# A change to a kernel

A Trainium2 kernel in Tile. Each change is traced through the code before it is run; then its result is given, and at the end why.

## The inputs

The reference program's inputs, by name, type and shape:

~~~text
x: float32 [4, 512, 512]
ctx_1024: float32 [4, 512, 256]
L0_xattn_Wq: float32 [128, 256]
L0_xattn_bq: float32 [128]
L0_xattn_Wk: float32 [128, 256]
L0_xattn_bk: float32 [128]
L0_ffn_ln1_w: float32 [512]
L0_ffn_ln2_w: float32 [512]
L0_ffn_wq: float32 [512, 2048]
L0_ffn_wk: float32 [512, 2048]
L0_ffn_wv: float32 [512, 2048]
L0_ffn_wo: float32 [2048, 512]
L0_ffn_gate_w: float32 [16, 512]
L0_ffn_eg_w: float32 [16, 352, 512]
L0_ffn_eu_w: float32 [16, 352, 512]
L0_ffn_ed_w: float32 [16, 512, 352]
L0_ffn_sg_w: float32 [704, 512]
L0_ffn_su_w: float32 [704, 512]
L0_ffn_sd_w: float32 [512, 704]
~~~

## The kernel

This version passes the check below. Parts that the changes do not touch are left out, as marked.

~~~python
import math
from contextlib import ExitStack
import concourse.bass as bass
import concourse.tile as tile
from concourse import mybir
from concourse.masks import make_identity
from concourse._compat import with_exitstack
F16 = mybir.dt.float16
F32 = mybir.dt.float32
I32 = mybir.dt.int32
U32 = mybir.dt.uint32
AF = mybir.ActivationFunctionType
ALU = mybir.AluOpType
AX = mybir.AxisListType
P = 128
B, S, D = 4, 512, 512
T = B * S
C = D // P
NT = S // P
CC = 256 // P
H, HD = 16, 128
G = 8
HG = H // G
GW = HG * HD
E, K, I = 16, 6, 352
SI = 704
G2 = 2 * I
IP = 3 * P
SR = SI - 5 * P
LB = T // P
CAP = 832
FB = CAP // P
HB = CAP - FB * P
CUTS = (0, FB // 2 * P, CAP)
CW = CAP - CUTS[1]
ON = 60
ROWS = E * T + 1
WS = 256.0
HS = 16.0
VS = 64.0
PS = 4096.0
GS = 8.0
LAG = 1
MLAG = 2
PSC = 1.0 / (HS * WS)
@with_exitstack
def xattn_moe_block_kernel(ctx: ExitStack, tc: tile.TileContext, x, ctxT, wqkx, bqk, ln1, ln2,
                           wqk, wv, wo, gate, ew0, ew1, ed, sgu, sd, out, stop=None):
    nc = tc.nc
    const = ctx.enter_context(tc.tile_pool(name="const", bufs=1))
    hpool = ctx.enter_context(tc.tile_pool(name="hpool", bufs=4))
    dram = ctx.enter_context(tc.tile_pool(name="dram", bufs=1, space=bass.MemoryType.DRAM))
    psum = ctx.enter_context(tc.tile_pool(name="psum", bufs=1, space=bass.MemoryType.PSUM))
    NB = dict(a=3, s=3, w=2)
    def bank(tag, name):
        return psum.tile([P, 512], F32, tag=tag, name=name, bufs=NB[tag])
    pin = tc.keep_in_program_order
    def split(hi, lo, src, scale):
        return (nc.scalar.activation(hi, src, AF.Copy, scale=scale),
                nc.vector.scalar_tensor_tensor(lo, src, scale, hi, ALU.mult, ALU.subtract))
    def split1(hi, lo, src, eng=nc.vector):
        nc.scalar.activation(hi, src, AF.Copy)
        eng.tensor_tensor(lo, src, hi, ALU.subtract)
    def mm3(o, terms, start=True, stop=True, hold=None):
        n = len(terms)
        for j, (lh, ll, rh, rl) in enumerate(terms):
            ins = nc.tensor.matmul(o, lh, rh, start=start and j == 0, stop=False)
            if hold and j == 0:
                after(ins, hold)
            nc.tensor.matmul(o, lh, rl, start=False, stop=False)
            ins = nc.tensor.matmul(o, ll, rh, start=False, stop=stop and j == n - 1)
        return ins
    def flip(o, i):
        return nc.sync.dma_start_transpose(out=o, in_=i)
    def after(ins, first):
        tc.add_manual_dep(ins.ins, first.ins.name,
                          mybir.DependencyInfo(mybir.DependencyClass.NoSync, mybir.DependencyReason.DATA),
                          reason="order on the queue")
    mhalf = const.tile([P, NT], F32, name="mhalf")
    nc.vector.memset(mhalf, -0.5)
    def rsqrt(o, v, eps):
        n = o.shape[1]
        nc.vector.tensor_scalar(o, v, eps, None, ALU.add)
        nc.gpsimd.tensor_tensor(o, o, mhalf[:, :n], ALU.pow)
    ident = const.tile([P, P], F32, name="ident")
    make_identity(nc, ident)
    tri = const.tile([P, P], F32, name="tri")
# ... lines 88 to 90 left out
    causal = const.tile([P, S], F32, name="causal")
    nc.vector.memset(causal, 0.0)
    nc.vector.tensor_scalar(causal[:, S - P:], tri, -1e9, None, ALU.mult)
    su = const.tile([P, P], F16, name="su")
    nc.vector.tensor_copy(su, tri)
    onesm = const.tile([P, P], F16, name="onesm")
    nc.vector.memset(onesm, 1.0)
    ioi = const.tile([P, E], I32, name="ioi")
    nc.gpsimd.iota(ioi, pattern=[[1, E]], base=0, channel_multiplier=0)
    ioe = const.tile([P, E], F32, name="ioe")
    nc.vector.tensor_copy(ioe, ioi)
    kp1 = const.tile([P, K], F32, name="kp1")
    nc.vector.tensor_scalar(kp1, ioe[:, :K], 1.0, None, ALU.add)
    ebase = const.tile([P, E], F32, name="ebase")
    nc.vector.tensor_scalar(ebase, ioe, float(T), 1.0, ALU.mult, ALU.add)
    iopi = const.tile([P, 1], I32, name="iopi")
    nc.gpsimd.iota(iopi, pattern=[[0, 1]], base=0, channel_multiplier=1)
    iop = const.tile([P, 1], F32, name="iop")
    nc.vector.tensor_copy(iop, iopi)
    hid_d = [dram.tile([P, NT, D], F32, name=f"hid_d{b}") for b in range(B)]
    x1_d = [dram.tile([P, NT, D], F32, name=f"x1_d{b}") for b in range(B)]
    wqk_d = [dram.tile([P, 2048], F16, name=f"wqk_d{h}") for h in range(H)]
    wv_d = [dram.tile([P, 8 * GW], F16, name=f"wv_d{g}") for g in range(G)]
    wo_d = [dram.tile([P, 2 * HG * D], F16, name=f"wo_d{g}") for g in range(G)]
    xs_d = dram.tile([ROWS, 2 * D], F16, name="xs_d")
    r_d = [dram.tile([P, NT, D], F32, name=f"r_d{b}") for b in range(B)]
    y_d = dram.tile([E * CAP + 1, D], F32, name="y_d")
    yo_d = dram.tile([ROWS, D], F32, name="yo_d")
    cw = const.tile([P, B * NT, K], F32, name="cw")
    tid = const.tile([P, B * NT, K], F32, name="tid")
    slot = const.tile([P, B * NT, K], F32, name="slot")
    slotu = const.tile([P, B * NT, K], U32, name="slotu")
    macc = const.tile([P, E], F16, name="macc0")
    nc.vector.memset(macc, 0.0)
    scat = []
    zz = {}
    hT = [None] * B
    h2T = [None] * B
    rctx = ctx.enter_context(ExitStack())
    rp = rctx.enter_context(tc.tile_pool(name="rp", bufs=1, reuse_waits="tile"))
    h2ps = {}
    bctx = ctx.enter_context(ExitStack())
    def bpool(name, bufs=2):
        return bctx.enter_context(tc.tile_pool(name=name, bufs=bufs, reuse_waits="tile"))
    actx = ctx.enter_context(ExitStack())
    ap_ = actx.enter_context(tc.tile_pool(name="ap", bufs=1, side="right", reuse_waits="tile"))
    at_ = actx.enter_context(tc.tile_pool(name="at", bufs=2, side="right", reuse_waits="tile"))
    asm = actx.enter_context(tc.tile_pool(name="asm", bufs=4, side="right", reuse_waits="tile"))
    stg = bpool("stg")
    wp = bpool("wp")
    wg = bpool("wg")
    hq = bpool("hq")
    vp = bpool("vp")
    he = bpool("he")
    ht = bpool("ht")
    bsm = bpool("bsm", 5)
    xp = bpool("xp")
    x2p = bpool("x2p", 1)
    def ctx_load(b):
        t = stg.tile([P, 1024], F32, tag="st", name="ct32").rearrange("p (c s) -> p c s", c=CC)
        nc.sync.dma_start(t, ctxT[b])
        return t
    ct0 = ctx_load(0)
    wx32 = at_.tile([P, 2 * CC * P], F32, tag="f", name="wx32")
    nc.sync.dma_start(wx32, wqkx.rearrange("p a c d -> p (a c d)"))
    wxp = ap_.tile([P, 2, 2 * CC * P], F16, name="wxp")
    split(wxp[:, 0], wxp[:, 1], wx32, WS)
    bx = ap_.tile([P, 2], F32, name="bx")
    nc.sync.dma_start(bx, bqk)
    ln1b = ap_.tile([P, D], F32, name="ln1b")
    early_st = {}
    def xattn(b):
        ct32 = ctx_load(b) if b else ct0
        xt = (ap_ if b else x2p).tile([P, NT, D], F32, tag="xt" if b else "x2", name=f"xt{b}")
        nc.sync.dma_start(xt, x[b].rearrange("(t p) d -> p t d", p=P))
        if b == 0:
            nc.sync.dma_start(ln1b, ln1.partition_broadcast(P))
            for nm, src in (("wqk0", wqk[0]), ("wv0", wv[0])):
                t = vp.tile([P, NT, 2, GW], F16, tag="vt", name=f"{nm}_st")
                early_st[nm] = t.rearrange("p t a d -> p (t a d)").bitcast(F32)
                nc.sync.dma_start(early_st[nm], src)
        ctp = ap_.tile([P, 2, CC, S], F16, name="ctp")
        for j, ins in enumerate(split(ctp[:, 0], ctp[:, 1], ct32, HS)):
            if b == 1:
                after(ins, zz["sm", 0][j])
        spare = dict(pm=[(he, "pe3"), (xp, "h2"), (he, "pe3"), (xp, "x1t")],
                     lx=[(wg, "wo")], pn=[(hq, "qk0"), (hq, "qk1")], lh=[(he, "pn3"), (rp, "h2p")])
        spare.update(hu=spare["pm"], qf=spare["pm"], hd=spare["lx"], hh=spare["lh"])
        used = {}
        def tmp(nm, dt):
            n = 1024 if dt is F16 else S
            if b:
                return at_.tile([P, n], dt, tag="h" if dt is F16 else "f", name=nm)
            i = used[nm] = used.get(nm, -1) + 1
            if nm in ("lx", "hd"):
                if i % 2 == 0:
                    used[nm, 0] = wg.tile([P, 1024], F32, tag="wo", name=nm)
                return used[nm, 0][:, i % 2 * S:(i % 2 + 1) * S]
            pool, tag = spare[nm][i % len(spare[nm])]
            return pool.tile([P, n], dt, tag=tag, name=nm, bufs={"h2": 1, "x1t": 1, "h2p": 4}.get(tag))
        def pair(t):
            return t, t[:, :S], t[:, S:]
        lnp, ptp = ((ap_ if b else ht).tile([P, 2 * C, S], F16, tag=nm if b else "pt", name=f"{nm}{b}")
                    for nm in ("lnp", "ptp"))
        rs = asm.tile([P, NT], F32, name="rs4", bufs=2)
        nb = asm.tile([P, NT], F32, name="nb4", bufs=2)
        def stats():
            mv = asm.tile([P, NT, 2], F32, name="mvs", bufs=2)
            for m in range(NT):
                st = asm.tile([P, 6], F32, name="st")
                ins = nc.vector.bn_stats(st, xt[:, m, :])
                if b == 1 and m == 0:
                    after(ins, zz["hh", 0])
                nc.vector.bn_aggr(mv[:, m, :], st)
            zz["rs", b] = nc.vector.tensor_scalar(rs, mv[:, :, 1], 1e-5, 1.0 / (WS * WS), ALU.add, ALU.mult)
            nc.gpsimd.tensor_tensor(rs, rs, mhalf, ALU.pow)
            nc.vector.scalar_tensor_tensor(nb, mv[:, :, 0], -1.0, rs, ALU.mult, ALU.mult)
        def layer_norm(m):
            lx = tmp("lx", F32)
            nc.gpsimd.tensor_scalar(lx, xt[:, m, :], rs[:, m:m + 1], nb[:, m:m + 1], ALU.mult, ALU.add)
            lh, hi, lo = pair(tmp("lh", F16))
            nc.scalar.activation(hi, xt[:, m, :], AF.Identity, bias=nb[:, m:m + 1], scale=rs[:, m:m + 1])
            (nc.gpsimd if b or m > 1 else nc.vector).tensor_tensor(lo, lx, hi, ALU.subtract)
            flip(lnp[:, :, m * P:(m + 1) * P], lh)
        if b == 0:
            stats()
# ... lines 217 to 219 left out
        for a in range(2):
            ps = bank("a", f"xq{b}_{a}")
            w0 = [a * CC * P + c * P for c in range(CC)]
            mm3(ps, [(wxp[:, 0, w0[c]:w0[c] + P], wxp[:, 1, w0[c]:w0[c] + P],
                      ctp[:, 0, c, :], ctp[:, 1, c, :]) for c in range(CC)],
                hold=zz["xm", 0, 3] if b == 1 and a >= 1 else None)
            t = ap_.tile([P, 2, S], F16, name=f"xqk{a}", bufs=2)
            qf = tmp("qf", F32)
            ins = nc.vector.tensor_scalar(qf, ps, PSC, bx[:, a:a + 1], ALU.mult, ALU.add)
            if b == 0:
                after(ins, zz["rs", 0])
            split1(t[:, 0], t[:, 1], qf)
            qk.append(t)
        if b == 0:
            after(nc.vector.tensor_scalar(ln1b, ln1b, HS, None, ALU.mult), zz["rs", 0])
        yield
        for m in range(NT):
            ml = slice(m * P, (m + 1) * P)
            if b:
                if m == 0:
                    stats()
                layer_norm(m)
# ... lines 242 to 244 left out
            nm = asm.tile([P, 1], F32, name="nm")
# ... lines 246 to 249 left out
            sm = asm.tile([P, 1], F32, name="sm")
            nc.scalar.activation(pm, ps, AF.Exp, bias=nm, accum_out=sm)
            rc = asm.tile([P, 1], F32, name="rc")
            nc.vector.reciprocal(rc, sm)
            nc.vector.tensor_scalar(rc, rc, PS, None, ALU.mult)
            pn, hi, lo = pair(tmp("pn", F16))
            zz["sm", b] = split(hi, lo, pm, rc)
            zz["ptp", b] = flip(ptp[:, :, ml], pn)
            yield
        hT[b] = hpool.tile([P, 2 * C, S], F16, tag="hT", name=f"hT{b}")
        for t in range(NT):
            ps = bank("w", f"xm{b}_{t}")
            tl = slice(t * P, (t + 1) * P)
            xv = xt[:, t, :]
            zz["xm", b, t] = mm3(ps, [(lnp[:, c, tl], lnp[:, C + c, tl], ptp[:, c], ptp[:, C + c]) for c in range(C)])
            nc.vector.scalar_tensor_tensor(xv, ps, 1.0 / (WS * PS), xv, ALU.mult, ALU.add)
            q = nc.gpsimd if b else nc.sync
            q.dma_start(x1_d[b][:, t, :], xv)
            st = asm.tile([P, 6], F32, name="st")
            nc.vector.bn_stats(st, xv)
            mv = asm.tile([P, 2], F32, name="mv")
            nc.vector.bn_aggr(mv, st)
            r2 = asm.tile([P, 2], F32, name="r2")
            nc.vector.tensor_scalar(r2[:, 0:1], mv[:, 1:2], 1e-5, None, ALU.add)
            nc.vector.tensor_scalar(r2[:, 1:2], mv[:, 1:2], 1.0 + 1e-6, 1e-11, ALU.mult, ALU.add)
            nc.gpsimd.tensor_tensor(r2, r2, mhalf[:, :2], ALU.pow)
# ... lines 276 to 278 left out
            nb = asm.tile([P, 1], F32, name="nb")
# ... lines 280 to 290 left out
    if stop == "A":
        for b in range(B):
            for _ in xattn(b):
                pass
        return
    bg = [xattn(b) for b in range(B)]
    def step(b, n=1):
        for _ in range(n):
            next(bg[b], None)
    step(0, 99)
    ln2b = const.tile([P, D], F32, name="ln2b")
    nc.sync.dma_start(ln2b, ln2.partition_broadcast(P))
    after(nc.vector.tensor_scalar(ln2b, ln2b, HS, None, ALU.mult), zz["sm", 0][1])
    zrow = xp.tile([1, D], F32, tag="x1t", name="zrow", bufs=1)
    nc.vector.memset(zrow, 0.0)
    nc.gpsimd.dma_start(y_d[0:1, :], zrow)
    nc.gpsimd.dma_start(yo_d[0:1, :], zrow)
    g32 = const.tile([P, C * E], F32, name="g32")
    nc.sync.dma_start(g32, gate)
    gtp = const.tile([P, 2, C, E], F16, name="gtp")
    gtf = gtp.rearrange("p a c e -> p a (c e)")
    for j, ins in enumerate(split(gtf[:, 0], gtf[:, 1], g32, WS)):
        after(ins, zz["sm", 0][j])
    step(1, 1 + 2 * NT)
    shx = {}
    def shared_pool():
        actx.close()
        sp = ctx.enter_context(tc.tile_pool(name="sp", bufs=1, side="right", reuse_waits="tile"))
        shx["p"] = ctx.enter_context(tc.tile_pool(name="ac0", bufs=1, side="right", reuse_waits="tile"))
        shw = shx["w"] = sp.tile([P, 2, C * 2 * SI], F16, name="shw")
        sdw = shx["d"] = sp.tile([P, 2, 6 * D], F16, name="sdw")
        for j in range(0, C * 2 * SI, 1024):
            pieces.append((shw[:, :, j:min(j + 1024, C * 2 * SI)], sgu[:, j:min(j + 1024, C * 2 * SI)]))
        for j in range(0, 6 * D, 1024):
            pieces.append((sdw[:, :, j:j + 1024], sd[:, j:j + 1024]))
    def fetch(b, pool, tag, n, src, scr, nm):
        w = pool.tile([P, 2, n], F16, tag=tag, name=f"{nm}_{b}")
        if b > 0:
            nc.gpsimd.dma_start(w.rearrange("p a n -> p (a n)"), scr)
            return w
        first = nm in early_st
        if first:
            st_ = early_st[nm]
        else:
            st_ = stg.tile([P, 1024], F32, tag="st", name=f"{nm}_st")
            ins = nc.sync.dma_start(st_[:, :n], src)
            if nm == "wqk1":
                after(ins, zz["hT", 0])
        for j, ins in enumerate(split(w[:, 0], w[:, 1], st_[:, :n], WS)):
            if first:
                after(ins, zz["sm", 0][j])
        ins = (nc.sync if nm == "wqk0" else nc.gpsimd).dma_start(scr, w.rearrange("p a n -> p (a n)"))
        if nm != "wqk0":
            zz["pad"] = ins
        if nm == "wqk0":
            after(ins, zz["ptp", 0])
        return w
    pieces = []
    loaded = []
    def shared_weights():
        if loaded:
            dst, st_ = loaded.pop()
            for ins in split(dst[:, 0], dst[:, 1], st_, WS):
                pin(ins)
            if not pieces:
                nc.vector.tensor_copy(dst[SR:, 0, D:], dst[:SR, 1, D:])
        if pieces:
            dst, src = pieces.pop(0)
            n = src.shape[1]
            st_ = stg.tile([P, 1024], F32, tag="st", name="shst")[:, :n]
            pin(nc.gpsimd.dma_start(st_, src))
            loaded.append((dst, st_))
    def scatter(n):
        while scat and n:
            tt, k = scat.pop(0)
            ins = nc.gpsimd.indirect_dma_start(
                out=xs_d, out_offset=bass.IndirectOffsetOnAxis(ap=slotu[:, tt, k:k + 1], axis=0),
                in_=h2ps[tt], in_offset=None)
            tc.declare_no_dep(ins.ins, group="scat", reason="the slots differ")
            tc.add_to_no_dep_group("scat", ins.ins)
            scats.append(ins)
            n -= 1
    scats = []
    def pad_rows(e):
        r = e * T + CAP + 1 - 3 * HB
        dst = xs_d[r:r + 3 * HB, :].rearrange("r d -> (r d)").rearrange("(p a n) -> p a n", p=P, a=2)
        src = causal[:, :S - P].bitcast(F16).unsqueeze(1).to_broadcast([P, 2, 2 * (S - P)])
        after(nc.gpsimd.dma_start(dst, src), zz["pad"])
    def route1(b, x2):
        ms = bsm.tile([P, NT], F32, name="rms")
        for t in range(NT):
            sq = xp.tile([P, D], F16, tag="h2", name="rsq", bufs=1)
            nc.scalar.activation(sq, x2[:, t, :], AF.Square, scale=1.0 / math.sqrt(D),
                                 accum_out=ms[:, t:t + 1])
        rr = bsm.tile([P, NT], F32, name="rrs")
        rsqrt(rr, ms, 1e-6)
        h2T[b] = hpool.tile([P, 2 * C, S], F16, tag="hT", name=f"h2T{b}")
        for t in range(NT):
            tt = b * NT + t
            tl = slice(t * P, (t + 1) * P)
            h2 = xp.tile([P, D], F32, tag="h2", name="h2", bufs=1)
            nc.vector.scalar_tensor_tensor(h2, x2[:, t, :], rr[:, t:t + 1], ln2b, ALU.mult, ALU.mult)
            h2p = h2ps[tt] = rp.tile([P, 2 * D], F16, tag="h2p", name="h2p", bufs=4)
            split1(h2p[:, :D], h2p[:, D:], h2, nc.vector if b == B - 1 else nc.gpsimd)
            zz["flip"] = flip(h2T[b][:, :, tl], h2p)
            x1t = xp.tile([P, D], F32, tag="x1t", name="x1t", bufs=1)
            nc.gpsimd.dma_start(x1t, x1_d[b][:, t, :])
            nc.gpsimd.tensor_tensor(x1t, x1t, x2[:, t, :], ALU.add)
            nc.gpsimd.dma_start(r_d[b][:, t, :], x1t)
    def route2(b):
        lg = bank("s", f"lg{b}")
        for t in range(NT):
            tl = slice(t * P, (t + 1) * P)
            n = 0
            for c in range(C):
                for a in range(2):
                    for e in range(2):
                        nc.tensor.matmul(lg[:, t * E:(t + 1) * E], h2T[b][:, a * C + c, tl], gtp[:, e, c, :],
                                         start=n == 0, stop=n == 15)
                        n += 1
        bs = slice(b * NT, (b + 1) * NT)
        lgv = lg[:, :NT * E].rearrange("p (t e) -> p t e", e=E)
        mx = rp.tile([P, NT], F32, name="gmx", bufs=1)
        nc.vector.tensor_reduce(mx, lgv, AX.X, ALU.max)
        pr = rp.tile([P, NT, E], F32, name="gpr", bufs=1)
        nc.vector.tensor_tensor(pr, lgv, mx.unsqueeze(2).to_broadcast([P, NT, E]), ALU.subtract)
        nc.scalar.activation(pr, pr, AF.Exp, scale=PSC)
        sm = rp.tile([P, NT], F32, name="gsm", bufs=1)
        nc.vector.tensor_reduce(sm, pr, AX.X, ALU.add)
        rc = rp.tile([P, NT], F32, name="grc", bufs=1)
        nc.vector.reciprocal(rc, sm)
        nc.vector.tensor_tensor(pr, pr, rc.unsqueeze(2).to_broadcast([P, NT, E]), ALU.mult)
        v8 = rp.tile([P, NT, 8], F32, name="v8", bufs=1)
        i8 = rp.tile([P, NT, 8], U32, name="i8", bufs=1)
        for t in range(NT):
            nc.vector.max(v8[:, t, :], pr[:, t, :])
            nc.vector.max_index(i8[:, t, :], v8[:, t, :], pr[:, t, :])
        sv = rp.tile([P, NT], F32, name="gsv", bufs=1)
        nc.vector.tensor_reduce(sv, v8[:, :, :K], AX.X, ALU.add)
        rv = rp.tile([P, NT], F32, name="grv", bufs=1)
        nc.vector.reciprocal(rv, sv)
        ix = rp.tile([P, NT, K], F32, name="ix", bufs=1)
        nc.vector.tensor_copy(ix, i8[:, :, :K])
        oh = rp.tile([P, NT * K, E], F32, name="oh", bufs=1)
        nc.vector.tensor_tensor(
            oh, ix.rearrange("p t k -> p (t k)").unsqueeze(2).to_broadcast([P, NT * K, E]),
            ioe.unsqueeze(1).to_broadcast([P, NT * K, E]), ALU.is_equal)
        mf = rp.tile([P, NT, E], F32, name="mf", bufs=1)
        nc.vector.tensor_reduce(mf, oh.rearrange("p (t k) e -> p t e k", k=K), AX.X, ALU.add)
        mm = rp.tile([P, NT, E], F16, name="mm", bufs=1)
        nc.vector.tensor_copy(mm, mf)
        cs = mf
        for sft in (1, 2, 4, 8):
            nx = rp.tile([P, NT, E], F32, name="rcs", bufs=2)
            nc.vector.tensor_copy(nx[:, :, :sft], cs[:, :, :sft])
            nc.gpsimd.tensor_tensor(nx[:, :, sft:], cs[:, :, sft:], cs[:, :, :E - sft], ALU.add)
            cs = nx
        nc.gpsimd.tensor_tensor(cs, cs, mf, ALU.mult)
        nc.gpsimd.tensor_tensor(pr, pr, rv.unsqueeze(2).to_broadcast([P, NT, E]), ALU.mult)
        zz[b] = oh, mm, cs, pr
    def route3(b):
        nonlocal macc
        oh, mm, cs, pr = zz[b]
        bs = slice(b * NT, (b + 1) * NT)
        rk = bank("s", f"rk{b}")
        for t in range(NT):
            o = rk[:, t * E:(t + 1) * E]
            nc.tensor.matmul(o, su, mm[:, t, :], start=True, stop=False)
            nc.tensor.matmul(o, onesm, macc, start=False, stop=True)
            m2 = const.tile([P, E], F16, name=f"macc{b}_{t}")
            nc.gpsimd.tensor_tensor(m2, macc, mm[:, t, :], ALU.add)
            macc = m2
        rb = rp.tile([P, NT, E], F32, name="rb", bufs=1)
        nc.vector.tensor_tensor(rb, rk[:, :NT * E].rearrange("p (t e) -> p t e", e=E),
                                ebase.unsqueeze(1).to_broadcast([P, NT, E]), ALU.add)
        o4 = oh.rearrange("p (t k) e -> p t k e", k=K)
        w4 = rp.tile([P, NT * K, E], F32, name="w4", bufs=1)
        for t in range(NT):
            nc.vector.tensor_tensor(o4[:, t], cs[:, t, :].unsqueeze(1).to_broadcast([P, K, E]),
                                    kp1.unsqueeze(2).to_broadcast([P, K, E]), ALU.is_equal)
        for dst, val in ((slot, rb), (cw, pr)):
            for t in range(NT):
                nc.gpsimd.tensor_tensor(w4[:, t * K:(t + 1) * K, :], o4[:, t],
                                        val[:, t, :].unsqueeze(1).to_broadcast([P, K, E]), ALU.mult)
            nc.vector.tensor_reduce(dst[:, bs, :].rearrange("p t k -> p (t k)"), w4, AX.X, ALU.add)
        nc.gpsimd.tensor_tensor(w4, oh, ioe.unsqueeze(1).to_broadcast([P, NT * K, E]), ALU.mult)
        nc.vector.tensor_reduce(tid[:, bs, :].rearrange("p t k -> p (t k)"), w4, AX.X, ALU.add)
        nc.vector.tensor_copy(slotu[:, bs, :], slot[:, bs, :])
        for t in range(NT):
            for k in range(K):
                scat.append((b * NT + t, k))
    x2s, vts, aos, qks, pts = {}, {}, {}, {}, {}
    def values(b, g):
        hb = hT[b]
        wvt = fetch(b, wg, "wv", C * GW, wv[g], wv_d[g], f"wv{g}").rearrange("p a (c d) -> p a c d", c=C)
        vt = vts[b, g] = vp.tile([P, NT, 2, GW], F16, tag="vt", name="vt")
        for t2 in range(0, NT, 2):
            if t2:
                yield
            ps = bank("a", f"v{b}_{g}_{t2}").rearrange("p (t d) -> p t d", t=2)
            for t in range(t2, t2 + 2):
                tl = slice(t * P, (t + 1) * P)
                mm3(ps[:, t - t2], [(hb[:, c, tl], hb[:, C + c, tl], wvt[:, 0, c], wvt[:, 1, c])
                                    for c in range(C)])
            split(vt[:, t2:t2 + 2, 0], vt[:, t2:t2 + 2, 1], ps, VS * PSC)
    def queries(b, h):
        hb = hT[b]
        wt = fetch(b, wp, "wqk", 1024, wqk[h], wqk_d[h], f"wqk{h}").rearrange("p l (a c d) -> p l a c d", a=2, c=C)
        qk = qks[b, h] = []
        pss = [bank("a", f"qk{b}_{h}_{a}") for a in range(2)]
        w = S // 2 if b == h == 0 else S
        for j in range(0, S, w):
            if j:
                yield
            for a in range(2):
                mm3(pss[a][:, j:j + w], [(wt[:, 0, a, c], wt[:, 1, a, c], hb[:, c, j:j + w], hb[:, C + c, j:j + w])
                                         for c in range(C)])
        for a, ps in enumerate(pss):
            t = hq.tile([P, 2, S], F16, tag=f"qk{a}", name=f"qkt{a}")
            split(t[:, 0], t[:, 1], ps, PSC * (4.0 / math.sqrt(HD) if a == 0 else 0.25))
            qk.append(t)
    def scores(b, h):
        qk = qks[b, h]
        pt = pts[b, h] = ht.tile([P, 2 * NT, S], F16, tag="pt", name="pt")
        for t in range(NT):
            w = (t + 1) * P
            tl = slice(t * P, w)
            if t == 2:
                ps = low
            else:
                ps = bank("s", f"sc{b}_{h}_{t}")
            if t == 0:
                low, ps = ps[:, P:], ps[:, :P]
            nc.tensor.matmul(ps[:, :w], qk[0][:, 0, tl], qk[1][:, 0, :w], start=True, stop=False)
            nc.tensor.matmul(ps[:, :w], qk[0][:, 0, tl], qk[1][:, 1, :w], start=False, stop=False)
            nc.tensor.matmul(ps[:, :w], qk[0][:, 1, tl], qk[1][:, 0, :w], start=False, stop=True)
            nm = bsm.tile([P, 1], F32, name="bnm")
            pe = he.tile([P, w], F32, tag=f"pe{t}", name=f"pe{t}")
            nc.vector.tensor_tensor_reduce(pe, ps[:, :w], causal[:, S - w:], -1.0, 3e38, ALU.add, ALU.min, nm)
            sm = bsm.tile([P, 1], F32, name="bsum")
            nc.scalar.activation(pe, pe, AF.Exp, bias=nm, scale=-1.0, accum_out=sm)
            rc = bsm.tile([P, 1], F32, name="brc")
            nc.vector.reciprocal(rc, sm)
            nc.vector.tensor_scalar(rc, rc, PS, None, ALU.mult)
            pn = he.tile([P, 2 * w], F16, tag=f"pn{t}", name=f"pn{t}")
            pv = pn.rearrange("p (k a q) -> p k a q", a=2, q=P)
            split(pv[:, :, 0], pv[:, :, 1], pe.rearrange("p (k q) -> p k q", q=P), rc)
            flip(pt[:, :2 * (t + 1), tl], pn)
    def attend(b, h):
        g, hh = divmod(h, HG)
        vt, pt = vts[b, g], pts[b, h]
        if hh == 0:
            aos[b, g] = vp.tile([P, HG, 2, S], F16, name="ao")
        ao = aos[b, g]
        pv = bank("w", f"av{b}_{h}")
        hl = slice(hh * HD, (hh + 1) * HD)
        for k in range(NT):
            mm3(pv[:, k * P:], [(vt[:, k, 0, hl], vt[:, k, 1, hl], pt[:, 2 * k, k * P:],
                                 pt[:, 2 * k + 1, k * P:])], start=k == 0, stop=k == NT - 1)
        split(ao[:, hh, 0], ao[:, hh, 1], pv, 1.0 / PS)
    def project(b, g):
        if g == 0:
            x2s[b] = x2p.tile([P, NT, D], F32, tag="x2", name="x2")
            nc.gpsimd.dma_start(x2s[b], hid_d[b])
        ao, x2 = aos[b, g], x2s[b]
        wot = fetch(b, wg, "wo", HG * D, wo[g], wo_d[g], f"wo{g}").rearrange("p a (c d) -> p a c d", c=HG)
        for t in range(NT):
            tl = slice(t * P, (t + 1) * P)
            ps = bank("w", f"wo{b}_{g}_{t}")
            mm3(ps, [(ao[:, j, 0, tl], ao[:, j, 1, tl], wot[:, 0, j], wot[:, 1, j]) for j in range(HG)])
            nc.vector.scalar_tensor_tensor(x2[:, t, :], ps, 1.0 / (VS * WS), x2[:, t, :], ALU.mult, ALU.add)
    accs = {}
    def residual(b):
        if b not in accs:
            pool = hpool if b else shx["p"]
            accs[b] = pool.tile([P, NT, D], F32, tag="hT", name=f"acc{b}")
            nc.sync.dma_start(accs[b], r_d[b])
        return accs[b]
    SH = S // 2
    def gate_up(b, half, hid, tmp):
        shw = shx["w"]
        cl = slice(half * SH, (half + 1) * SH)
        hs = hid().rearrange("p (i a s) -> p i a s", i=6, a=2)
        for ic in range(6):
            R = P if ic < 5 else SR
            def proj(ps, a):
                o0 = ic * 8 * P + a * C * P
                mm3(ps, [(shw[:, 0, o0 + c * P:o0 + (c + 1) * P], shw[:, 1, o0 + c * P:o0 + (c + 1) * P],
                          h2T[b][:, c, cl], h2T[b][:, C + c, cl]) for c in range(C)])
            t = tmp()
            sg, hf = t[:, :SH], t[:, SH:]
            pg = bank("a", f"sg{b}_{half}_{ic}")[:, :SH]
            proj(pg, 0)
            nc.scalar.activation(sg[:R], pg[:R], AF.Silu, scale=PSC)
            if ic < 5:
                pu = bank("w", f"su{b}_{half}_{ic}")[:, :SH]
                proj(pu, 1)
                nc.vector.scalar_tensor_tensor(hf[:R], pu, GS * PSC, sg[:R], ALU.mult, ALU.mult)
            else:
                nc.vector.tensor_scalar(hf[:R], pg[R:2 * R], GS * PSC, None, ALU.mult)
                nc.vector.tensor_tensor(hf[:R], hf[:R], sg[:R], ALU.mult)
            split1(hs[:R, ic, 0], hs[:R, ic, 1], hf[:R])
            if ic == 5:
                nc.scalar.activation(hs[R:2 * R, ic, 0], hf[:R], AF.Copy)
        return hs
    def store(tt, acc):
        nc.sync.dma_start(out[tt // NT, (tt % NT) * P:(tt % NT + 1) * P, :], acc)
# ... lines 598 to 608 left out
            if last:
                store(b * NT + t, acc[:, t])
    def early():
        return (lambda: ht.tile([P, 2 * NT, S], F16, tag="pt", name="hs0").rearrange("p k s -> p (k s)")[:, :12 * SH],
                lambda: stg.tile([P, 1024], F32, tag="st", name="sg0")[:, :2 * SH])
    NH = B * H
    ready = []
    for n in range(NH + LAG + 1):
        if n < NH:
            b, h = divmod(n, H)
            if h == 0:
                for j in range(1, b + 1):
                    step(j, 99)
                if b == B - 1:
                    shared_pool()
            parts = [queries(b, h)]
            if h % HG == 0:
                parts.append(values(b, h // HG))
            if n == 0:
                parts.reverse()
# ... lines 629 to 633 left out
        m = n - LAG
        if n == NH:
            hs0 = [gate_up(0, 0, *early())]
        if n == NH + 1:
            hs0.append(gate_up(0, 1, *early()))
        if ready:
            b, g = ready.pop()
            if g == 1:
                project(b, 0)
            if g:
                project(b, g)
            if g == G - 1:
                route1(b, x2s[b])
                if stop == "B":
                    nc.sync.dma_start(out[b].rearrange("(t p) d -> p t d", p=P), x2s[b])
        if n < NH:
            scores(*divmod(n, H))
        if 0 <= m < NH:
            b, h = divmod(m, H)
            attend(b, h)
            if h % HG == HG - 1:
                ready.append((b, h // HG))
        if m >= H:
            b, h = divmod(m - H, H)
            if h == 3:
                route2(b)
            elif h == 4:
                route3(b)
            scatter(2)
            shared_weights()
        if H // 2 <= n < H // 2 + E:
            pad_rows(n - H // 2)
        if n < NH:
            b, h = divmod(n, H)
            step(min(b + 1, B - 1), 2 if h < 10 else 1)
    if stop == "B":
        return
    for half in range(2):
        shared_down(0, half, hs0[half])
    bctx.close()
    st2 = ctx.enter_context(tc.tile_pool(name="st2", bufs=2, side="right", reuse_waits="tile"))
    def shared_up(b, half):
        return gate_up(b, half, lambda: st2.tile([P, 12 * SH], F16, name="hs"),
                       lambda: st2.tile([P, 2 * SH], F32, name="sgt"))
    def shared(b, half):
        shared_down(b, half, shared_up(b, half))
    route2(B - 1)
    route3(B - 1)
    scatter(B * NT * K)
    for half in range(2):
        shared(1, half)
    rctx.close()
    xin = ctx.enter_context(tc.tile_pool(name="xin", bufs=3, reuse_waits="tile"))
    mw = ctx.enter_context(tc.tile_pool(name="mw", bufs=2, reuse_waits="tile"))
    mp = ctx.enter_context(tc.tile_pool(name="mp", bufs=2, reuse_waits="tile"))
    ms1 = ctx.enter_context(tc.tile_pool(name="ms1", bufs=1, reuse_waits="tile"))
    GA = G2 - HB
    NA = C * GA
    def part(dsts, src, n, first=False):
        st_ = mw.tile([P, IP * 4], F32, tag="est", name="est", bufs=3)
        src(st_[:, :n])
        o = 0
        for hi, lo in dsts:
# ... lines 697 to 704 left out
    def weights(load, first=False):
        wt = mw.tile([P, 2, NA], F16, name="wt")
        wb = mw.tile([P, C, 2, HB], F16, name="wb")
        dt = mw.tile([P, 2, 3 * D], F16, name="dt")
        for j in range(2):
            cl, ca = slice(j * 2, j * 2 + 2), slice(j * 2 * GA, (j + 1) * 2 * GA)
            part([(wt[:, 0, ca], wt[:, 1, ca]), (wb[:, cl, 0], wb[:, cl, 1])],
                 lambda o, j=j: load(o, (ew0, ew1)[j]), 2 * G2, first)
        part([(dt[:, 0], dt[:, 1])], lambda o: load(o, ed), 3 * D, first)
        return wt, wb, dt
    def static_weights(e):
        def load(dst, src):
            nc.sync.dma_start(dst, src[e * P:(e + 1) * P, :])
        return weights(load, e == 0)
    cps = bank("s", "cnt")
    nc.tensor.matmul(cps[:, :E], onesm, macc, start=True, stop=True)
    cnt = ms1.tile([P, E], F32, name="cnt")
    nc.vector.tensor_copy(cnt, cps[:, :E])
    NL = LB - FB
    thr = ms1.tile([P, NL], F32, name="thr")
    nc.vector.tensor_scalar(thr, ioe[:, FB:], float(P), float(CAP), ALU.mult, ALU.max)
    gt = ms1.tile([P, E, NL], F32, name="gt")
    nc.vector.tensor_tensor(gt, cnt.unsqueeze(2).to_broadcast([P, E, NL]),
                            thr.unsqueeze(1).to_broadcast([P, E, NL]), ALU.is_gt)
    mt = ms1.tile([P, E], F32, name="mt")
    nc.vector.tensor_reduce(mt, gt, AX.X, ALU.add)
    cs = mt
    for sft in (1, 2, 4, 8):
        nx = ms1.tile([P, E], F32, name=f"cs{sft}")
# ... lines 734 to 736 left out
    tot = ms1.tile([1, 1], I32, name="tot")
    nc.vector.tensor_copy(tot, cs[0:1, E - 1:E])
    fl = ms1.tile([P, E], F32, name="fl")
    nc.vector.tensor_scalar(fl, cs, iop, None, ALU.is_le)
    ex = ms1.tile([P, 1], F32, name="ex")
    nc.vector.tensor_reduce(ex, fl, AX.X, ALU.add)
    nc.vector.tensor_tensor(fl, fl, mt, ALU.mult)
    eb = ms1.tile([P, 1], F32, name="eb")
    nc.vector.tensor_reduce(eb, fl, AX.X, ALU.add)
    ri = ms1.tile([P, 1], F32, name="ri")
    nc.vector.scalar_tensor_tensor(ri, ex, float(LB), iop, ALU.mult, ALU.add)
    nc.vector.tensor_tensor(ri, ri, eb, ALU.subtract)
    nc.vector.tensor_scalar(ri, ri, float(FB), float(E * LB - 1), ALU.add, ALU.min)
    nc.vector.tensor_scalar(ex, ex, float(E - 1), None, ALU.min)
    def spread(v, base, nm):
        dg = ms1.tile([P, P], F16, tag="dg", name=nm + "d")
        nc.vector.tensor_scalar(dg, ident, v, None, ALU.mult)
        wps = bank("s", nm + "p")
        nc.tensor.matmul(wps[:, :P], onesm, dg, start=True, stop=True)
        wf = ms1.tile([P, P], F32, tag="wf", name=nm + "f")
        nc.vector.tensor_scalar(wf, wps[:, :P], float(P), iop, ALU.mult, ALU.add)
        w = ms1.tile([P, P], U32, name=nm)
        nc.vector.tensor_scalar(w, wf, base, None, ALU.add)
        return w
    wix = spread(ex, 0.0, "wix")
    xix = spread(ri, 1.0, "xix")
    xts = {}
    def rows_in(e, h):
        lo, hi = CUTS[h], CUTS[h + 1]
        t = xts[e, h] = xin.tile([P, 2 * C, hi - lo], F16, tag="xT", name="xT")
        flip(t, xs_d[1 + e * T + lo:1 + e * T + hi, :])
# ... lines 768 to 773 left out
    rk, lt = (ms1.tile([P, B * NT * K], F32, name=nm) for nm in ("rkk", "rlt"))
    yru = ms1.tile([P, B * NT, K], U32, name="yru")
    yrc = ms1.tile([P, B * NT, K], U32, name="yrc")
    nc.vector.scalar_tensor_tensor(rk, tf, -float(T), sf, ALU.mult, ALU.add)
    nc.vector.tensor_scalar(lt, rk, float(CAP + 1), None, ALU.is_lt)
    nc.vector.scalar_tensor_tensor(rk, tf, float(CAP), rk, ALU.mult, ALU.add)
    nc.vector.tensor_tensor(rk, rk, lt, ALU.mult)
# ... lines 781 to 784 left out
    RI = (P, P, I - 2 * P)
    pend = []
    count = [0]
    def gate_up_rows(wt, wb, xT, w, half, tick=lambda: None):
# ... lines 789 to 791 left out
        hT = mp.tile([P, 3, 2 * CW], F16, name="hT_e")
        m = w - half
        def cut(ic, R, hf):
            nc.scalar.activation(hT[:R, ic, :w], hf, AF.Copy)
            nc.vector.tensor_tensor(hT[:R, ic, w + half:2 * w], hf[:, :m], hT[:R, ic, :m], ALU.subtract)
            if half:
                nc.vector.tensor_tensor(hT[:R, ic, w:w + half], hf[:, m:], hT[:R, ic, m:w], ALU.subtract)
        for ic in range(2):
            pg = bank("a", f"g{n}_{ic}")[:, :w]
            pu = bank("w", f"u{n}_{ic}")[:, :w]
            for ps, o in ((pg, 2 * ic * P), (pu, (2 * ic + 1) * P)):
                mm3(ps, [(wt[:, 0, c * GA + o:c * GA + o + P], wt[:, 1, c * GA + o:c * GA + o + P], xh[c], xl[c])
                         for c in range(C)])
            sg = mp.tile([P, CW], F32, name="sg")[:, :w]
            nc.scalar.activation(sg, pg, AF.Silu, scale=PSC)
            hf = mp.tile([P, CW], F32, name="hf")[:, :w]
# ... lines 808 to 811 left out
        pb = bank("w", f"u{n}_2")[:, :w]
        mm3(pa, [(wt[:, 0, c * GA + 4 * P:c * GA + 5 * P], wt[:, 1, c * GA + 4 * P:c * GA + 5 * P], xh[c], xl[c])
                 for c in range(C)])
        for c in range(C):
# ... lines 816 to 818 left out
        M, Q = P // 2, P // 4
        hf = mp.tile([P, CW], F32, name="hf")[:, :w]
        sa = mp.tile([P, CW], F32, name="sg")[:, :w]
        nc.scalar.activation(sa[M:], pa[:M], AF.Silu, scale=PSC)
        nc.vector.scalar_tensor_tensor(hf[:M], pa[M:], GS * PSC, sa[M:], ALU.mult, ALU.mult)
        sb = mp.tile([P, D], F32, tag="sb", name="sb")[:, :w]
# ... lines 825 to 829 left out
        tick()
        return hT
    def down_rows(dt, hT, lo, n, ll, put):
        ps = bank("s", f"y{lo}")
        yt = mp.tile([P, D], F32, name="yt")
# ... lines 835 to 838 left out
        else:
            for ic, R in enumerate(RI):
                for a in range(2):
                    nc.tensor.matmul(ps, hT[:R, ic, lo:lo + 2 * n], dt[:R, a, ic * D:(ic + 1) * D],
                                     start=ic == a == 0, stop=ic == 2 and a == 1)
            y2 = mp.tile([P, D], F32, tag="sb", name="y2")
            nc.scalar.activation(y2[:n], ps[n:], AF.Copy, scale=1.0 / (GS * WS))
            nc.vector.scalar_tensor_tensor(yt[:n], ps[:n], 1.0 / (GS * WS), y2[:n], ALU.mult, ALU.add)
        put(yt[:n])
    def flush(tick=lambda: None):
        while pend:
            down_rows(*pend.pop(0))
            tick()
    def expert(wd, e):
        wt, wb, dt = wd
        def put(r):
            return lambda yt: nc.sync.dma_start(y_d[r:r + yt.shape[0], :], yt)
        for h in range(2):
            w = CUTS[h + 1] - CUTS[h]
            half = w % P
            hT = gate_up_rows(wt, wb, xts.pop((e, h)), w, half, tick)
            flush(tick)
            for lo in range(0, w, P):
                pend.append((dt, hT, lo, min(P, w - lo), w + half + lo, put(1 + e * CAP + CUTS[h] + lo)))
            yield
    def extra(o):
        def load(dst, src):
            nc.gpsimd.indirect_dma_start(out=dst, out_offset=None, in_=src,
                                         in_offset=bass.IndirectOffsetOnAxis(ap=wix[:, o:o + 1], axis=0))
        wt, wb, dt = weights(load)
        xg = mp.tile([P, 2 * D], F16, name="xg", bufs=1)
        nc.gpsimd.indirect_dma_start(out=xg, out_offset=None, in_=xs_d,
                                     in_offset=bass.IndirectOffsetOnAxis(ap=xix[:, o:o + 1], axis=0))
        xT = xin.tile([P, 2 * C, P], F16, tag="xT", name="xTo")
        flip(xT, xg)
        hT = gate_up_rows(wt, wb, xT, P, 0)
        def put(yt):
            nc.gpsimd.indirect_dma_start(out=yo_d, out_offset=bass.IndirectOffsetOnAxis(ap=xix[:, o:o + 1], axis=0),
                                         in_=yt, in_offset=None)
        down_rows(dt, hT, 0, P, P, put)
    gathered = []
# ... lines 880 to 882 left out
    def place():
        i = ring["n"] % ring["w"]
        if i == 0:
            ring["t"] = ring["new"]()
        ring["n"] += 1
        return ring["t"][:, i]
    def lookahead(new, w, keep):
        ring.update(n=0, w=w, new=new, keep=keep)
    def gather():
        k, idx, src, tt = todo.pop(0)
        yg = place()
        nc.gpsimd.indirect_dma_start(out=yg, out_offset=None, in_=src,
                                     in_offset=bass.IndirectOffsetOnAxis(ap=idx[:, tt, k:k + 1], axis=0))
        gathered.append((k, tt, yg))
        add(ring["keep"])
    def add(keep):
        while len(gathered) > keep:
            k, tt, yg = gathered.pop(0)
            acc = residual(tt // NT)[:, tt % NT]
            pin(nc.vector.scalar_tensor_tensor(acc, yg, cw[:, tt, k:k + 1], acc, ALU.mult, ALU.add))
            if k == K - 1 and tt not in late:
                store(tt, acc)
    def gather_all(keep=None):
        while todo:
            gather()
        if keep is not None:
            add(keep)
    def want(k, idx, src, tts=range(B * NT)):
        todo.extend((k, idx, src, tt) for tt in tts)
    def tick():
        left = ring["steps"]
        ring["steps"] = max(left - 1, 1)
        for _ in range(-(-len(todo) // left)):
            gather()
    lookahead(lambda: st2.tile([P, 3, D], F32, tag="hs", name="yg"), 3, 4)
# ... lines 918 to 920 left out
        for h, _ in enumerate(expert(wd, e)):
# ... lines 922 to 930 left out
    lookahead(lambda: xin.tile([P, 3, D], F32, tag="xT", name="yg"), 3, 7)
# ... lines 932 to 948 left out
def _pc(a, n):
    return a.reshape(n, 128, -1).transpose(1, 0, 2)
# ... lines 951 to 981 left out
_OUTS = [((B, S, D), "float32")]
def kernel(**inputs):
# ... lines 984 to 990 left out
    for name, a in host_layout(inputs).items():
        arrays[f"in_{name}_dram"] = a
        args.append(nc.dram_tensor(f"in_{name}_dram", a.shape, _mybir.dt.from_np(a.dtype), kind="ExternalInput").ap())
    for i, (shape, dtype) in enumerate(_OUTS):
        dt = _mybir.dt.from_np(_np.dtype(dtype))
        args.append(nc.dram_tensor(f"out_{i}_dram", shape, dt, kind="ExternalOutput").ap())
# ... lines 997 to 1001 left out
~~~

## The check

Each version is built for the chip and then run in the instruction-level simulator with its race detector on. The run must end, and the outputs must be finite and agree with the reference within bounds. A version can fail by a data race, a semaphore race, a deadlock, NaN or inf, wrong values, a read of memory that it has not written, or a refusal by the build. The simulator fills memory that was never written with NaN and refuses most reads of bytes that still belong to an earlier tile. Tile gives a tile its slot at its first write; tiles of one tag take their slots in the order in which the code first writes them, while other ready work may be reordered; a deadlock over slots is found when the kernel is built.

## Change 1, to the kernel above

~~~diff
--- before.py
+++ after.py
@@ -120,7 +120,7 @@
     tid = const.tile([P, B * NT, K], F32, name="tid")
     slot = const.tile([P, B * NT, K], F32, name="slot")
     slotu = const.tile([P, B * NT, K], U32, name="slotu")
-    macc = const.tile([P, E], F16, name="macc0")
+    macc = const.tile([P, E], F16, tag="macc", name="macc0", bufs=3)
     nc.vector.memset(macc, 0.0)
     scat = []
     zz = {}
@@ -145,7 +145,7 @@
     ht = bpool("ht")
     bsm = bpool("bsm", 5)
     xp = bpool("xp")
-    x2p = bpool("x2p", 1)
+    x2p = bpool("x2p")
     def ctx_load(b):
         t = stg.tile([P, 1024], F32, tag="st", name="ct32").rearrange("p (c s) -> p c s", c=CC)
         nc.sync.dma_start(t, ctxT[b])
@@ -169,7 +169,7 @@
                 t = vp.tile([P, NT, 2, GW], F16, tag="vt", name=f"{nm}_st")
                 early_st[nm] = t.rearrange("p t a d -> p (t a d)").bitcast(F32)
                 nc.sync.dma_start(early_st[nm], src)
-        ctp = ap_.tile([P, 2, CC, S], F16, name="ctp")
+        ctp = ap_.tile([P, 2, CC, S], F16, tag="lnp", name="ctp")
         for j, ins in enumerate(split(ctp[:, 0], ctp[:, 1], ct32, HS)):
             if b == 1:
                 after(ins, zz["sm", 0][j])
@@ -190,8 +190,10 @@
             return pool.tile([P, n], dt, tag=tag, name=nm, bufs={"h2": 1, "x1t": 1, "h2p": 4}.get(tag))
         def pair(t):
             return t, t[:, :S], t[:, S:]
-        lnp, ptp = ((ap_ if b else ht).tile([P, 2 * C, S], F16, tag=nm if b else "pt", name=f"{nm}{b}")
-                    for nm in ("lnp", "ptp"))
+        def wide(nm):
+            return (ap_ if b else ht).tile([P, 2 * C, S], F16, tag=nm if b else "pt", name=f"{nm}{b}")
+        lnp = None if b else wide("lnp")
+        ptp = wide("ptp")
         rs = asm.tile([P, NT], F32, name="rs4", bufs=2)
         nb = asm.tile([P, NT], F32, name="nb4", bufs=2)
         def stats():
@@ -223,7 +225,7 @@
             mm3(ps, [(wxp[:, 0, w0[c]:w0[c] + P], wxp[:, 1, w0[c]:w0[c] + P],
                       ctp[:, 0, c, :], ctp[:, 1, c, :]) for c in range(CC)],
                 hold=zz["xm", 0, 3] if b == 1 and a >= 1 else None)
-            t = ap_.tile([P, 2, S], F16, name=f"xqk{a}", bufs=2)
+            t = ap_.tile([P, 2, S], F16, name=f"xqk{a}")
             qf = tmp("qf", F32)
             ins = nc.vector.tensor_scalar(qf, ps, PSC, bx[:, a:a + 1], ALU.mult, ALU.add)
             if b == 0:
@@ -232,6 +234,7 @@
             qk.append(t)
         if b == 0:
             after(nc.vector.tensor_scalar(ln1b, ln1b, HS, None, ALU.mult), zz["rs", 0])
+        lnp = lnp or wide("lnp")
         yield
         for m in range(NT):
             ml = slice(m * P, (m + 1) * P)
@@ -323,11 +326,17 @@
             pieces.append((shw[:, :, j:min(j + 1024, C * 2 * SI)], sgu[:, j:min(j + 1024, C * 2 * SI)]))
         for j in range(0, 6 * D, 1024):
             pieces.append((sdw[:, :, j:j + 1024], sd[:, j:j + 1024]))
-    def fetch(b, pool, tag, n, src, scr, nm):
+    held, partner, seen = {}, {}, set()
+    def fetch(b, g, pool, tag, n, src, scr, nm):
+        if held.get(nm, (None,))[0] == (b, g):
+            return held.pop(nm)[1]
         w = pool.tile([P, 2, n], F16, tag=tag, name=f"{nm}_{b}")
-        if b > 0:
+        if (b, g) in partner:
+            held[nm] = partner[b, g], w
+        if nm in seen:
             nc.gpsimd.dma_start(w.rearrange("p a n -> p (a n)"), scr)
             return w
+        seen.add(nm)
         first = nm in early_st
         if first:
             st_ = early_st[nm]
@@ -457,7 +466,7 @@
             o = rk[:, t * E:(t + 1) * E]
             nc.tensor.matmul(o, su, mm[:, t, :], start=True, stop=False)
             nc.tensor.matmul(o, onesm, macc, start=False, stop=True)
-            m2 = const.tile([P, E], F16, name=f"macc{b}_{t}")
+            m2 = const.tile([P, E], F16, tag="macc", name=f"macc{b}_{t}", bufs=3)
             nc.gpsimd.tensor_tensor(m2, macc, mm[:, t, :], ALU.add)
             macc = m2
         rb = rp.tile([P, NT, E], F32, name="rb", bufs=1)
@@ -482,7 +491,7 @@
     x2s, vts, aos, qks, pts = {}, {}, {}, {}, {}
     def values(b, g):
         hb = hT[b]
-        wvt = fetch(b, wg, "wv", C * GW, wv[g], wv_d[g], f"wv{g}").rearrange("p a (c d) -> p a c d", c=C)
+        wvt = fetch(b, g, wg, "wv", C * GW, wv[g], wv_d[g], f"wv{g}").rearrange("p a (c d) -> p a c d", c=C)
         vt = vts[b, g] = vp.tile([P, NT, 2, GW], F16, tag="vt", name="vt")
         for t2 in range(0, NT, 2):
             if t2:
@@ -495,7 +504,7 @@
             split(vt[:, t2:t2 + 2, 0], vt[:, t2:t2 + 2, 1], ps, VS * PSC)
     def queries(b, h):
         hb = hT[b]
-        wt = fetch(b, wp, "wqk", 1024, wqk[h], wqk_d[h], f"wqk{h}").rearrange("p l (a c d) -> p l a c d", a=2, c=C)
+        wt = fetch(b, h // HG, wp, "wqk", 1024, wqk[h], wqk_d[h], f"wqk{h}").rearrange("p l (a c d) -> p l a c d", a=2, c=C)
         qk = qks[b, h] = []
         pss = [bank("a", f"qk{b}_{h}_{a}") for a in range(2)]
         w = S // 2 if b == h == 0 else S
@@ -549,11 +558,11 @@
                                  pt[:, 2 * k + 1, k * P:])], start=k == 0, stop=k == NT - 1)
         split(ao[:, hh, 0], ao[:, hh, 1], pv, 1.0 / PS)
     def project(b, g):
-        if g == 0:
+        if b not in x2s:
             x2s[b] = x2p.tile([P, NT, D], F32, tag="x2", name="x2")
             nc.gpsimd.dma_start(x2s[b], hid_d[b])
         ao, x2 = aos[b, g], x2s[b]
-        wot = fetch(b, wg, "wo", HG * D, wo[g], wo_d[g], f"wo{g}").rearrange("p a (c d) -> p a c d", c=HG)
+        wot = fetch(b, g, wg, "wo", HG * D, wo[g], wo_d[g], f"wo{g}").rearrange("p a (c d) -> p a c d", c=HG)
         for t in range(NT):
             tl = slice(t * P, (t + 1) * P)
             ps = bank("w", f"wo{b}_{g}_{t}")
@@ -612,13 +621,23 @@
         return (lambda: ht.tile([P, 2 * NT, S], F16, tag="pt", name="hs0").rearrange("p k s -> p (k s)")[:, :12 * SH],
                 lambda: stg.tile([P, 1024], F32, tag="st", name="sg0")[:, :2 * SH])
     NH = B * H
+    path = [(0, 0), (0, 1)]
+    for b in range(0, B, 2):
+        path += [(b + i, g) for g in range(2, G) for i in range(2)]
+        path += [(b + i, g) for g in range(2) for i in range(1, 3) if b + i < B]
+    partner.update((p, q) for p, q in zip(path, path[1:]) if p[1] == q[1])
+    heads = [(b, g * HG + j) for b, g in path for j in range(HG)]
+    opened = set()
+    left = {b: G for b in range(B)}
+    agenda = {}
     ready = []
+    bring = iter([j for j in range(2, B) for _ in range(5 * NT + 1)])
     for n in range(NH + LAG + 1):
         if n < NH:
-            b, h = divmod(n, H)
-            if h == 0:
-                for j in range(1, b + 1):
-                    step(j, 99)
+            b, h = heads[n]
+            if b not in opened:
+                opened.add(b)
+                step(b, 99)
                 if b == B - 1:
                     shared_pool()
             parts = [queries(b, h)]
@@ -638,34 +657,35 @@
             hs0.append(gate_up(0, 1, *early()))
         if ready:
             b, g = ready.pop()
-            if g == 1:
-                project(b, 0)
-            if g:
-                project(b, g)
-            if g == G - 1:
+            project(b, g)
+            left[b] -= 1
+            if not left[b]:
                 route1(b, x2s[b])
+                agenda[n + 2] = agenda[n + 3] = b
                 if stop == "B":
                     nc.sync.dma_start(out[b].rearrange("(t p) d -> p t d", p=P), x2s[b])
         if n < NH:
-            scores(*divmod(n, H))
+            scores(*heads[n])
         if 0 <= m < NH:
-            b, h = divmod(m, H)
+            b, h = heads[m]
             attend(b, h)
             if h % HG == HG - 1:
                 ready.append((b, h // HG))
-        if m >= H:
-            b, h = divmod(m - H, H)
-            if h == 3:
+        if n in agenda and n < NH:
+            b = agenda[n]
+            if n + 1 in agenda:
                 route2(b)
-            elif h == 4:
+            else:
                 route3(b)
-            scatter(2)
-            shared_weights()
+        scatter(6)
+        shared_weights()
         if H // 2 <= n < H // 2 + E:
             pad_rows(n - H // 2)
-        if n < NH:
-            b, h = divmod(n, H)
-            step(min(b + 1, B - 1), 2 if h < 10 else 1)
+        if n < 6:
+            step(1, 2)
+        else:
+            for j, _ in zip(bring, range(2 - n % 2)):
+                step(j)
     if stop == "B":
         return
     for half in range(2):
~~~

### Trace

1. Hunks, in order.
- `macc` becomes a tag with `bufs=3`.
- `x2p` gets two slots.
- `ctp` takes tag `lnp` in `ap_` (`bufs=1`).
- `lnp`/`ptp` creation is split by `wide`; `xqk` drops to one slot; `lnp` for b>0 is named after the `xq` projections.
- `fetch` gains `held`, `partner`, `seen` and an argument `g`; its three callers pass it.
- `project` opens `x2s[b]` on first use and runs for every group.
- The main loop follows `path`/`heads`. `agenda` places `route2`/`route3`, `scatter(6)` and `shared_weights()` run on every trip, and `bring` drives `step(2)` and `step(3)`.

2. Does `path` cover every group once? It gives (0,0),(0,1); 12 entries alternating batches 0 and 1 over g=2..7; (1,0),(2,0),(1,1),(2,1); 12 entries alternating 2 and 3; then (3,0),(3,1). The total is 2+12+4+12+2 = 32 groups, 64 heads, equal to `NH`. Batch 1 opens at n=6, batch 2 at index 15 (n=30), batch 3 at index 19 (n=38).

3. Can `held` give the wrong weights? (0,2) fetches wqk4 and wqk5 into the two `wp` slots, and (1,2) pops them under the test `held.get(nm, (None,))[0] == (b, g)`. The next `wqk` tile comes only after those reads are coded. `wv` and `wo` have at most one held tile per name. (1,0)->(2,0) reloads from scratch because `nm in seen`; the scratch was written at (0,0). This closes.

4. `x2` slots: the order is xt0, x2_0, x2_1, x2_2, x2_3. x2_2 starts at index 15 and takes x2_0's slot, whose last use is `route1(0)` after index 12. x2_3 starts at index 19, after batch 1 ends at index 16. No three are live.

5. `macc`: the matmul reads the old value, m2 is written from it, and the old slot returns two trips later. Three slots suffice. The last `macc` stays for `cps`. `agenda` for batch 2: its last group, index 28, is popped at n=59, so routing falls at 60 and 61, below 64. Batch 3 would fall past the loop and is routed by the later `route2(B - 1)`.

6. Space: `x2p` adds 8 KiB per partition. `ctp` sharing removes 4 KiB, and two `xqk` tags losing a slot remove 4 KiB, so growth is about nil.

7. `bring` run by hand. `zip(bring, range(2 - n % 2))` asks `bring` first. When the range ends, the element already taken from `bring` is lost. An even n therefore consumes 3 elements and makes 2 steps; an odd n consumes 2 and makes 1. Of the 21 elements for batch 2, n=6..13 consume 20 and make 12 steps. At n=14 the 21st steps batch 2, the second step is already `step(3)`, and the third element is lost. Batch 2 has 13 steps when `xattn(3)` starts.

8. How many steps does `xattn` have? The body is partly left out. The printed counts are `step(1, 1 + 2 * NT)` = 9 through the softmax, and the new list's `5 * NT + 1` = 21, which is also 9 plus the 12 steps of `n < 6` for batch 1. Read so, there are three yields per `t` in the last loop. Then 13 steps leave batch 2 inside t=1, with the `xm2_2` and `xm2_3` matmuls not yet coded. They follow only from `step(b, 99)` at n=30. If the omitted lines hold one yield per `t`, 13 steps would suffice; that part is unseen.

9. What does the first step of `xattn(3)` need under the 21-step reading? It writes `ctp3`, tag `lnp`, one slot. The previous tile of the tag is `lnp2`, still read by
`zz["xm", b, t] = mm3(ps, [(lnp[:, c, tl], ...`
for t=2 and 3. So `ctp3` waits for `xm2_3`. With the old separate `ctp` tag this wait did not exist. `xt3` likewise waits for `xt2`.

10. Can `xm2_3` simply go ahead of its code position? Its bank has tag `w`, two slots, and is first written after the `av` and `wo` banks of the heads between n=14 and n=30. Those `av` banks need `pt`, which needs `scores`, which needs `queries`. Their banks have tag `a`:
`pss = [bank("a", f"qk{b}_{h}_{a}") for a in range(2)]`
For n=15 onward these are first written after `xq3_0` and `xq3_1`, also tag `a`. `xq3_0` reads `ctp3`.

11. The cycle is: `ctp3` waits for the release of `lnp2`; that waits for `xm2_3`; its `w` bank waits for the `av` banks of heads 15 and later; those wait for their `qk` banks in tag `a`; those wait for the first write of `xq3_0`; that waits for `ctp3`. Reordering of other ready work cannot break it, since every link is data, first-write order within a tag or the wait for the one slot of tag `lnp`. The build would find it.

12. Remaining places. `hT` pool: the first writes come in an order where `h2T[0]` at n=27 needs at most hT0's slot, whose readers end at index 12. `shared_pool` is entered at n=38 after `step(3, 99)`; its 9 pieces are loaded one per trip well before `gate_up` at n=64. `scatter(6)` drains `scat` faster than before. `lnp` inside `layer_norm` is a closure name bound before its call for b>0.

13. Weighing: weight sharing, slots for `x2`, `macc` and the routing order all close. The lost elements of `zip` start batch 3 before batch 2 ends, and the merged `lnp` tag turns that into a slot cycle. The remaining doubt is the number of yields in the omitted lines of `xattn`; if there are 13 the cycle is absent. The printed `5 * NT + 1` favours 21, so the forecast is a deadlock found at the build.

Verdict before the run: it deadlocks (chance of passing: 36 in 100).

### Result

The version deadlocked.

~~~text
DeadlockException: Deadlock detected!
Tile x1t_5636 (needed by I-5637, InstDMACopy from kernel.py::406) is waiting for a slot of tag 'x1t' (without tag= or offset=, a tile's tag is its name) of pool 'xp' (bufs=1); all of that tag's slots are held by x1t_5626.
Tile xt3_3399 (needed by I-3400, InstDMACopy from kernel.py::165) is waiting for a slot of tag 'xt' of pool 'ap' (bufs=1); all of that tag's slots are held by xt2_1903.
Tile ctp_3401 (needed by I-3402, InstActivation from kernel.py::59) is waiting for a slot of tag 'lnp' of pool 'ap' (bufs=1); all of that tag's slots are held by lnp2_1935.
Tile wqk11_0_3806 (needed by I-3809, InstActivation from kernel.py::59) is waiting for a slot of tag 'wqk' of pool 'wp' (bufs=2); all of that tag's slots are held by wqk10_0_3605, wqk9_0_3050.
Tile wo5_st_4195 (needed by I-4196, InstDMACopy from kernel.py::345) is waiting for a slot of tag 'st' of pool 'stg' (bufs=2); all of that tag's slots are held by ct32_3397, wqk11_st_3807.
If the tiles on a line above must be live at the same time, raise bufs= for their tag or give some of them another tag.
  line 1017, in kernel: with _tile.TileContext(nc, schedule_with_timeline_sim=True) as tc:
~~~

## Trying a fix

Steps 7 to 11 found this: `ctp_3401` waits on `lnp2_1935` and `xt3_3399` on `xt2_1903`, because `zip` loses elements of `bring`. Asking the `range` first stops that loss and keeps the shared `lnp` tag; no other printed `zip` consumes an iterator that is kept.

~~~diff
--- before.py
+++ after.py
@@ -685,5 +685,5 @@
             step(1, 2)
         else:
-            for j, _ in zip(bring, range(2 - n % 2)):
+            for _, j in zip(range(2 - n % 2), bring):
                 step(j)
     if stop == "B":
~~~

Two trips now use exactly three elements: n=6..19 gives batch 2 its 21 steps, n=20..33 gives batch 3 its own, before both open at n=30 and n=38. Main risks: 8 KiB more in `x2p` beside the shared pool, and `route1(3)` at n=65 coded before the last scatters of batch 2 free their `h2p` slots. Those scatters look free to go ahead, so a pass is likely. Chance of passing: 82 in 100.

The patched version passed the check.

The run confirms that asking the `range` first clears the build and the simulator check; the patched version was not run on a chip. The patch cures the fault and gives up no part of the change. The late `h2p` order and the 8 KiB in `x2p` caused no failure here, though no run tested them alone. That `xattn` needs exactly 21 steps is not proven. A separate tag for `ctp` alone would leave `xt3` waiting for `xt2`.

## Why change 1 failed

The rule is from the message and the stated slot order: a tile waits until the holder of its tag's slot is released, and a cycle of such waits, closed through data and through the order of first writes within a tag, is found at the build. Before the change, the end of trip n stepped only batch `min(b + 1, B - 1)`, and the loop of `step(j, 99)` at `h == 0` finished the batch being opened before the next one's generator could start. The one-slot tag `xt` was safe by that order, and `ctp` also had a tag of its own.

On a chip. The build stops while the instructions are being ordered, so no program exists and nothing reaches a chip.

The trace in hindsight. The forecast was right. Step 7 decided it, and its count holds; steps 9 to 11 gave the cycle, and the run of the patched version supports it, since only the order of the `zip` arguments was changed.

Step 3 needs a correction at "(1,0)->(2,0) reloads from scratch": (1,0) reloads, but the pair is in `partner`, so (2,0) pops the held tile. Step 5 is false in "routing falls at 60 and 61": popped at n=59, `agenda[n + 2] = agenda[n + 3] = b` gives 61 and 62, still below 64. Step 6 balances `x2p` against `ap_`, but `actx.close()` ends `ap_`, so beside the shared pool the 8 KiB is not offset by those savings; the build accepted it.

Step 8 rested on left-out lines for the yields per `t`. The deadlock shows that 13 steps leave `lnp2` and `xt2` in use, which fits 21. The patched version passed, so no second fault showed.

To carry over. When a change paces generators with `zip` over a shared iterator, check which argument is drawn first and count the elements lost per trip. Then check whether the next generator can start while the previous one still holds every slot of a tag that the next one needs, and whether the release of such a slot waits in turn, through data, first-write order or any other wait or order, for the next one's work; only then is there a cycle.
